# Two-layer graph message passing with gated, normalised node updates

A Trainium2 kernel in raw Bass, and a series of changes to it. Each change is traced through the code, then its result is given.

The kernel runs five phases separated by `next_phase`: node projection, then edge messages and node updates for each of two layers. Nodes and edges are cut into 49 groups of 512 rows, and `walk` runs the stages of each engine at a fixed group offset, with most buffers split into two halves by group parity. In a node-update phase SP loads the two partial sums and the old features, Pool adds and scales the sums into `total` and, in layer 0, `y`, ACT forms squares or gates and square roots, and DVE gates or scales, adds and normalises into `x1`. In layer 0 PE also transposes `x1` for the next projection. Each hand-over and each reuse of a half is ordered by counting semaphores, which `g.done(layer)` and `g.uses(layer)` turn into wait values.

## The inputs

The reference program's inputs, by name, type and shape:

~~~text
x: float32 [25000, 160]
src: int32 [25000]
dst: int32 [25000]
edge_attr_4: float32 [25000, 4]
edge_attr_64: float32 [25000, 64]
edge_attr_8: float32 [25000, 8]
node_vec1: float32 [25000, 1]
L0_gnn_W1_0: float32 [64, 64]
L0_gnn_W1_1: float32 [32, 32]
L0_gnn_Wfc1: float32 [8, 64]
L0_gnn_Wfc2: float32 [64, 64]
L0_gnn_Wfc3: float32 [64, 224]
L0_gnn_W2_0: float32 [96, 64]
L0_gnn_W2_1: float32 [128, 32]
L0_gnn_Wsc0: float32 [64, 64]
L0_gnn_Wsc1: float32 [32, 32]
L0_gnn_g0: float32 [64]
L0_gnn_g1: float32 [32]
L1_gnn_lin1_ws: float32 [64, 64]
L1_gnn_lin1_wv: float32 [32, 32]
L1_gnn_fc_w1: float32 [64, 64]
L1_gnn_fc_w2: float32 [64, 224]
L1_gnn_sc_ws: float32 [64, 96]
L1_gnn_sc_wv: float32 [32, 32]
L1_gnn_lin2_ws: float32 [96, 96]
L1_gnn_lin2_wv: float32 [128, 32]
~~~

## The kernel

This version passes the check below. Parts that the changes do not touch are left out, as marked.

~~~python
from contextlib import ExitStack
import concourse.bass as bass
import concourse.mybir as mybir
from concourse.alu_op_type import AluOpType as ALU
ACT = mybir.ActivationFunctionType
F32 = mybir.dt.float32
I32 = mybir.dt.int32
AX_X = mybir.AxisListType.X
P = 128
TILES = 4
ROWS = P * TILES
N_NODES = 25000
GROUPS = -(-N_NODES // ROWS)
N_PAD = GROUPS * ROWS
COLS = GROUPS * TILES
TABLES = 2
S_IN, V_IN, XYZ = 64, 32, 3
V3 = V_IN * XYZ
F_IN = S_IN + V3
HID = 64
W_ALL = 2 * S_IN + 3 * V_IN
OUT_S = (64, 96)
ATTR = (8, 64)
SLOT = 256
BANK = 512
EPS = 1e-5
NEIGHBOURS = 16.0
HIDDEN_SCALE = (ATTR[0] ** -0.5, ATTR[1] ** -0.5)
def _columns(widths):
    at, out = 0, {}
    for name, n in widths:
        out[name] = (at, at + n)
        at += n
    return out, at
WEIGHT_COLS, WEIGHT_WIDTH = _columns([
# ... lines 36 to 39 left out
class Group:
    def __init__(self, half, parity):
        self.half, self.parity = half, parity
        self.index = 2 * half + parity
        self.static = isinstance(half, int)
        self.reuses = not (self.static and half <= 0)
        self.is_first = self.static and self.index == 0
        self.is_last = self.static and self.index == GROUPS - 1
    def at(self, offset):
        halves, parity = divmod(self.parity + offset, 2)
        g = Group(self.half + halves, parity)
        return None if g.static and not 0 <= g.index < GROUPS else g
    def done(self, layer=0):
        return layer * GROUPS + self.index + 1
    def uses(self, layer=0):
        return layer * ((GROUPS + 1 - self.parity) // 2) + self.half + 1
def walk(eng, *stages):
    def step(g):
        for offset, stage in stages:
            if g.at(offset) is not None:
                stage(g.at(offset))
    for first in range(-max(offset for offset, _ in stages), 4):
        step(Group(first // 2, first % 2))
    with eng.Fori(2, GROUPS // 2) as i:
        step(Group(i, 0))
        step(Group(i, 1))
    for last in range(GROUPS - 1, GROUPS - min(0, min(offset for offset, _ in stages))):
        step(Group(last // 2, last % 2))
def build(nc, t, out):
    ctx = ExitStack()
    with ctx:
        def sb(name, shape, dt=F32):
            return ctx.enter_context(nc.sbuf_tensor(name, shape, dt))
        def ps(name, shape):
            return ctx.enter_context(nc.psum_tensor(name, shape, F32))
        def sem(name):
            return ctx.enter_context(nc.semaphore(name))
        def sem2(name):
            return [sem(f"{name}{b}") for b in range(2)]
        def dram(name, shape):
            return nc.dram_tensor(name, shape, F32).ap()
        h_tab = [dram("h_tab0", (N_PAD, F_IN)), dram("h_tab1", (N_PAD, F_IN))]
        ACC_W = [OUT_S[0] + V3, OUT_S[1] + V3]
        acc_tab = [[dram(f"acc_tab{l}{k}", (N_PAD + P, ACC_W[l])) for k in range(TABLES)] for l in range(2)]
        x1_tab = dram("x1_tab", (N_PAD, F_IN))
        def rows(tab, g):
            r0 = g.index * ROWS
            return tab[bass.ds(r0, ROWS), :].rearrange("(p j) f -> p (j f)", j=TILES)
        W = sb("W", [P, WEIGHT_WIDTH])
# ... lines 89 to 105 left out
        def weight(name, p0, p1):
            c0, c1 = WEIGHT_COLS[name]
            return W[p0:p1, c0:c1]
        idx_row = sb("idx_row", [P, 2, ROWS], I32)
        xs = sb("xs", [S_IN, 2, ROWS])
        xv = sb("xv", [V3, 2, ROWS])
        sc_sb = sb("sc_sb", [P, 2, TILES, ACC_W[1]])
        h_sb = sb("h_sb", [P, 2, TILES, F_IN])
        junk = sb("junk", [P, TILES, P])
        hg = sb("hg", [P, 2, TILES, F_IN])
        attr = sb("attr", [HID, 2, ROWS])
        hidden = sb("hidden", [P, ROWS])
        U = sb("U", [P, 2, TILES, 288])
# ... lines 119 to 122 left out
        pw_sb = sb("pw_sb", [P, TILES, V_IN])
        spread = sb("spread", [P, TILES, V3])
        msg = sb("msg", [P, TILES, ACC_W[1]])
        merged = sb("merged", [P, 2, TILES, ACC_W[1]])
        accs = sb("accs", [P, 2, TABLES, TILES * ACC_W[1]])
        xin = sb("xin", [P, 2, TILES, F_IN])
        y = sb("y", [P, 2, TILES, F_IN])
        total = sb("total", [P, 2, TILES, ACC_W[1]])
        sq = sb("sq", [P, TILES, F_IN])
        ms = sb("ms", [P, 2, 2, TILES])
        rms = sb("rms", [P, 2, 2, TILES])
        stats = sb("stats", [P, TILES, 6])
        mv = sb("mv", [P, TILES, 2])
        std = sb("std", [P, TILES])
        x1 = sb("x1", [P, 2, TILES, F_IN])
        psum = ps("psum", [P, 8 * BANK])
        consts_ready, weights_in, weights_zero, weights_ready = (
            sem("consts_ready"), sem("weights_in"), sem("weights_zero"), sem("weights_ready"))
        tables_in = sem("tables_in")
        idx_float, phase_end = sem("idx_float"), sem("phase_end")
        xT_in, idx_row_in = sem2("xT_in"), sem2("idx_row_in")
        node_mm, sc_evac, h_evac = sem("node_mm"), sem("sc_evac"), sem("h_evac")
        sc_out, h_out, zero_out = sem2("sc_out"), sem2("h_out"), sem("zero_out")
        counted, to_dump_ready = sem("counted"), sem("to_dump_ready")
        attr_in, hg_in = sem2("attr_in"), sem2("hg_in")
        h1_mm, h1_act, h2_mm, h2_act, w_mm = (sem("h1_mm"), sem("h1_act"), sem("h2_mm"), sem("h2_act"), sem("w_mm"))
# ... lines 149 to 156 left out
        sig = sb("sig", [P, TILES, OUT_S[1]])
        sq_ready, rms_ready, std_ready = sem("sq_ready"), sem("rms_ready"), sem("std_ready")
        ms_ready, var_ready, x1_ready = sem("ms_ready"), sem("var_ready"), sem("x1_ready")
        x1_tr, x1T_ready = sem("x1_tr"), sem("x1T_ready")
        total_sum, total_ready, sig_ready, gated = sem("total_sum"), sem("total_ready"), sem("sig_ready"), sem("gated")
        scaled, y_sum, bn_done, inverse_rms, inverse_std = (
            sem("scaled"), sem("y_sum"), sem("bn_done"), sem("inverse_rms"), sem("inverse_std"))
        ENGINES = 5
        def next_phase(eng, k):
            eng.drain().then_inc(phase_end, 1)
            eng.wait_ge(phase_end, ENGINES * k)
        waits_held = sem("waits_held")
        def hold(eng):
            eng.sem_inc(waits_held, 1)
        def blocks(name, p0, c0, src):
            first = WEIGHT_COLS[name][0]
            return [(W[p0 + V_IN * c:p0 + V_IN * (c + 1), first + c0 + V_IN * c:first + c0 + V_IN * (c + 1)], src)
                    for c in range(XYZ)]
        def part(name, p0, p1, c0, c1, src):
            first = WEIGHT_COLS[name][0]
            return [(W[p0:p1, first + c0:first + c1], src)]
# ... lines 178 to 197 left out
            def cols(name, a, b):
                c = WEIGHT_COLS[name][0]
                return (c + a, c + b)
# ... lines 201 to 210 left out
        def node_psum(base, j, a, b):
            return psum[:, (base + j) * BANK + a:(base + j) * BANK + b]
        def node_psum4(base, a, b):
            return psum[:, base * BANK:(base + TILES) * BANK].rearrange("p (j c) -> p j c", j=TILES)[:, :, a:b]
        H1_PS = psum[0:HID, 0:BANK]
        H2_PS = psum[HID:P, 0:BANK]
        W_PS = psum[:, BANK:3 * BANK].rearrange("p (j c) -> p j c", c=SLOT)
        T_PS = [psum[:, 3 * BANK:4 * BANK], psum[:, 4 * BANK:5 * BANK]]
        O_PS = psum[:, 5 * BANK:7 * BANK].rearrange("p (j c) -> p j c", c=SLOT)
        M_PS = psum[:, 7 * BANK:8 * BANK].rearrange("p (j c) -> p j c", c=SLOT)
        CHUNKS = ((0, 128), (128, 256), (256, 352))
        block = ctx.enter_context(nc.Block())
        @block.sync
        def _(sp):
            for k in range(2):
                sp.dma_start(idx_i[k][:], t[("src", "dst")[k] + "_cols"][:]).then_inc(tables_in, 16)
            sp.dma_start(sh[:], t["sh"].rearrange("p (c k) -> p c k", k=5)).then_inc(tables_in, 16)
            sp.dma_start(node_a[:], t["node_a"]).then_inc(tables_in, 16)
            sp.dma_start(gain[:], t["gain"].partition_broadcast(P)).then_inc(tables_in, 16)
            sp.wait_ge(weights_zero, 1)
            for dst, src in weight_dmas:
                sp.dma_start(dst, src).then_inc(weights_in, 16)
            def load_nodes(g):
                b = g.parity
                if g.reuses:
                    sp.wait_ge(node_mm, g.done() - 2)
                sp.dma_start(xs[:, b, :], t["xT"][g.index, 0:S_IN, :]).then_inc(xT_in[b], 16)
                sp.dma_start(xv[:, b, :], t["xT"][g.index, S_IN:F_IN, :]).then_inc(xT_in[b], 16)
            walk(sp, (0, load_nodes))
            next_phase(sp, 1)
            def load_edges(layer):
                k_add = ("src", "dst")[layer] + "_rows"
                def step(g):
                    b = g.parity
                    if g.reuses:
                        sp.wait_ge(h1_mm, g.done(layer) - 2)
                        sp.wait_ge(same_ready, g.done(layer) - 2)
                    sp.dma_start(attr[0:ATTR[layer], b, :], t[f"attrT{layer}"][g.index]).then_inc(attr_in[b], 16)
                    sp.dma_start(idx_row[:, b, :], t[k_add][g.index, :].partition_broadcast(P)).then_inc(attr_in[b], 16)
                    if layer == 0:
                        for k in range(1, TABLES):
                            sp.dma_start(rows(acc_tab[1][k], g), zeros[:, 0:TILES * ACC_W[1]]).then_inc(zero1_out, 16)
                walk(sp, (0, step))
            def load_sums(layer, x_src):
                w = ACC_W[layer]
                def step(g):
                    b = g.parity
                    if g.reuses:
                        sp.wait_ge(total_sum, g.done(layer) - 2)
                        sp.wait_ge(y_sum, g.done(layer) - 2)
                    for k in range(TABLES):
                        sp.dma_start(accs[:, b, k, 0:TILES * w], rows(acc_tab[layer][k], g)).then_inc(acc_in[b], 16)
                    sp.dma_start(xin[:, b, :, :].rearrange("p j f -> p (j f)"), rows(x_src, g)).then_inc(x_in[b], 16)
                walk(sp, (0, step))
            load_edges(0)
            sp.wait_ge(zero1_out, 16 * GROUPS * (TABLES - 1))
            next_phase(sp, 2)
            load_sums(0, t["x"])
            next_phase(sp, 3)
            load_edges(1)
            next_phase(sp, 4)
            load_sums(1, x1_tab)
            next_phase(sp, 5)
        @block.gpsimd
        def _(pool):
            pool.memset(W[:], 0.0).then_inc(weights_zero, 1)
            pool.memset(ident[:], 0.0).then_inc(consts_ready, 1)
            pool.memset(before[:], 1.0).then_inc(consts_ready, 1)
            pool.memset(eps[:], EPS).then_inc(consts_ready, 1)
            pool.memset(zeros[:], 0.0).then_inc(consts_ready, 1)
            pool.iota(dump_row[:], pattern=[[0, 1]], base=N_PAD, channel_multiplier=1,
# ... lines 282 to 288 left out
            def edges(layer):
                gather_by = idx_i[1 - layer]
                w = ACC_W[layer]
                def indices(g):
                    b = g.parity
                    if g.reuses:
                        pool.wait_ge(prod_ready, g.done(layer) - 2)
                        pool.wait_ge(u_ready, g.done(layer) - 2)
                    pool.tensor_copy(read_now[:, b, :], gather_by[:, bass.ds(g.index * TILES, TILES)]) \
                        .then_inc(read_now_ready, 1)
                    pool.wait_ge(read_now_ready, g.done(layer))
                    hold(pool)
                def gather(g, tiles):
                    b = g.parity
                    for j in tiles:
                        pool.indirect_dma_start(
                            out=hg[:, b, j, :], out_offset=None, in_=h_tab[layer][:, :],
                            in_offset=bass.IndirectOffsetOnAxis(ap=read_now[:, b, j:j + 1], axis=0)) \
                            .then_inc(hg_in[b], 16)
                def scatter(g, q):
                    b = g.parity
                    pool.wait_ge(add_now_ready, g.done(layer))
                    pool.wait_ge(merged_half, 2 * (g.done(layer) - 1) + q + 1)
                    hold(pool)
                    for j in range(2 * q, 2 * q + 2):
                        k = j % TABLES
                        before_this = layer * COLS // TABLES + g.index * (TILES // TABLES) + j // TABLES
                        if not g.static or before_this:
                            pool.wait_ge(added[k], 16 * before_this)
                            hold(pool)
                        pool.indirect_dma_start(
                            out=acc_tab[layer][k][:, :],
                            out_offset=bass.IndirectOffsetOnAxis(ap=add_now[:, b, j:j + 1], axis=0),
                            in_=merged[:, b, j, 0:w], in_offset=None, compute_op=ALU.add).then_inc(added[k], 16)
                walk(pool, (1, indices), (1, lambda g: gather(g, (0, 1))), (-2, lambda g: scatter(g, 0)),
                     (1, lambda g: gather(g, (2, 3))), (-2, lambda g: scatter(g, 1)))
                for k in range(TABLES):
                    pool.wait_ge(added[k], 16 * (layer + 1) * COLS // TABLES)
            def totals(layer):
                w = ACC_W[layer]
                def step(g):
                    b, n = g.parity, g.done(layer)
                    pool.wait_ge(acc_in[b], 16 * TABLES * g.uses(layer))
                    if g.reuses:
                        if layer == 0:
                            pool.wait_ge(sq_ready, n - 2)
                            pool.wait_ge(x1_ready, n - 2)
                        else:
                            pool.wait_ge(gated, g.done() - 2)
                    tot = total[:, b].rearrange("p j f -> p (j f)")[:, 0:TILES * w]
                    pool.tensor_tensor(tot, accs[:, b, 0, 0:TILES * w], accs[:, b, 1, 0:TILES * w], ALU.add) \
                        .then_inc(total_sum, 1)
                    pool.wait_ge(total_sum, n)
                    tot = tot.rearrange("p (j f) -> p j f", j=TILES)
                    if layer == 0:
                        factor = gain[:].unsqueeze(1).broadcast_to([P, TILES, w])
                    else:
                        factor = node_a[:, bass.ds(g.index * TILES, TILES)].unsqueeze(2).broadcast_to([P, TILES, w])
                    pool.tensor_tensor(y[:, b] if layer == 0 else tot, tot, factor, ALU.mult).then_inc(total_ready, 1)
                walk(pool, (0, step))
            edges(0)
            next_phase(pool, 2)
            totals(0)
            next_phase(pool, 3)
            edges(1)
            next_phase(pool, 4)
            totals(1)
            next_phase(pool, 5)
        @block.scalar
        def _(act):
            act.wait_ge(consts_ready, 7)
            for l in range(2):
                for k in range(TABLES):
                    act.dma_start(acc_tab[l][k][N_PAD:N_PAD + P, :], zeros[:, 0:ACC_W[l]]).then_inc(zero_out, 16)
            def project_out(layer, g, base):
                b, w = g.parity, ACC_W[layer]
                act.wait_ge(node_mm, g.done(layer))
                if g.reuses:
                    act.wait_ge(sc_out[b], 16 * (g.uses(layer) - 1))
                sc_buf = sc_sb[:, b].rearrange("p j f -> p (j f)")[:, 0:TILES * w]
                act.activation(sc_buf.rearrange("p (j f) -> p j f", j=TILES), node_psum4(base, S_IN, S_IN + w),
                               ACT.Copy).then_inc(sc_evac, 1)
                act.wait_ge(sc_evac, g.done(layer))
                act.dma_start(rows(acc_tab[layer][0], g), sc_buf).then_inc(sc_out[b], 16)
                if layer == 0:
                    for k in range(1, TABLES):
                        act.dma_start(rows(acc_tab[0][k], g), zeros[:, 0:TILES * w]).then_inc(zero_out, 16)
            def features_out(layer, g):
                b = g.parity
                act.wait_ge(h_evac, g.done(layer))
                act.dma_start(rows(h_tab[layer], g), h_sb[:, b].rearrange("p j f -> p (j f)")).then_inc(h_out[b], 16)
            def stores_landed(layer):
                for b in range(2):
                    last = (layer + 1) * ((GROUPS + 1 - b) // 2)
                    act.wait_ge(sc_out[b], 16 * last)
                    act.wait_ge(h_out[b], 16 * last)
                act.wait_ge(zero_out, 16 * (2 * TABLES + GROUPS * (TABLES - 1)))
            walk(act, (0, lambda g: project_out(0, g, TILES * g.parity)), (-1, lambda g: features_out(0, g)))
            stores_landed(0)
            next_phase(act, 1)
            def edges(layer):
                os_, w = OUT_S[layer], ACC_W[layer]
                def first_silu(g):
                    n = g.done(layer)
                    act.wait_ge(h1_mm, n)
                    act.activation(hidden[0:HID, :], H1_PS, ACT.Silu, scale=HIDDEN_SCALE[layer]).then_inc(h1_act, 1)
                def second_silu(g):
                    act.wait_ge(h2_mm, g.done(0))
                    act.activation(hidden[HID:P, :], H2_PS, ACT.Silu, scale=HID ** -0.5).then_inc(h2_act, 1)
                def turned_out(g, c):
                    n3 = 3 * (g.done(layer) - 1) + c + 1
                    n_rows = CHUNKS[c][1] - CHUNKS[c][0]
                    act.wait_ge(prod_tr, n3)
                    act.activation(prodT[0:n_rows, c, :], T_PS[c % 2][0:n_rows, :], ACT.Copy).then_inc(prodT_ready, 1)
                def merged_out(g):
                    b = g.parity
                    if g.reuses:
                        for k in range(TABLES):
                            base = layer * COLS // TABLES
                            act.wait_ge(added[k], 16 * (base + (g.index - 1) * (TILES // TABLES)))
                    for q in range(2):
                        act.wait_ge(merge_mm, 2 * (g.done(layer) - 1) + q + 1)
                        act.activation(merged[:, b, 2 * q:2 * q + 2, 0:w], M_PS[:, :, 0:w], ACT.Copy) \
                            .then_inc(merged_half, 1)
                def message_out(g):
                    n = g.done(layer)
                    act.wait_ge(out_mm, n)
                    if not g.is_first:
                        act.wait_ge(spread_ready, n - 1)
                    act.activation(pw_sb[:], O_PS[:, :, 0:V_IN], ACT.Copy).then_inc(pw_ready, 1)
                    if not g.is_first:
                        act.wait_ge(merge_mm, 2 * (n - 1))
                    act.activation(msg[:, :, 0:os_], O_PS[:, :, V_IN:V_IN + os_], ACT.Copy).then_inc(s_ready, 1)
                walk(act, (1, first_silu), (0, lambda g: turned_out(g, 0)), (0, lambda g: turned_out(g, 1)),
                     (0, lambda g: turned_out(g, 2)), *[(1, second_silu)] * (1 - layer), (-1, merged_out),
                     (0, message_out))
            edges(0)
            next_phase(act, 2)
            def squares(g):
                act.wait_ge(total_sum, g.done())
                if not g.is_first:
                    act.wait_ge(ms_ready, g.done() - 1)
                act.activation(sq[:].rearrange("p j f -> p (j f)"),
                               total[:, g.parity].rearrange("p j f -> p (j f)")[:, 0:TILES * F_IN],
                               ACT.Square).then_inc(sq_ready, 1)
            def root_mean_squares(g):
                b = g.parity
                act.wait_ge(ms_ready, g.done())
                for k, n_channels in enumerate((S_IN, V_IN)):
                    act.activation(rms[:, b, k, :], ms[:, b, k, :], ACT.Sqrt, bias=eps[:, 0:1],
                                   scale=1.0 / n_channels).then_inc(rms_ready, 1)
            def deviation(layer, g):
                act.wait_ge(var_ready, g.done(layer))
                act.activation(std[:], mv[:, :, 1], ACT.Sqrt, bias=eps[:, 0:1], scale=1.0).then_inc(std_ready, 1)
            def store_nodes(layer, g):
                act.wait_ge(x1_ready, g.done(layer))
                dst = x1_tab if layer == 0 else out
                act.dma_start(rows(dst, g), x1[:, g.parity].rearrange("p j f -> p (j f)")).then_inc(x1_out[g.parity], 16)
            def turned_nodes(g):
                act.wait_ge(x1_tr, g.done())
                act.activation(xs[:, 0, :], psum[0:S_IN, 0:BANK], ACT.Copy).then_inc(x1T_ready, 1)
                act.activation(xv[:, 0, :], psum[0:V3, BANK:2 * BANK], ACT.Copy).then_inc(x1T_ready, 1)
            walk(act, (-1, lambda g: deviation(0, g)), (1, squares), (-1, lambda g: store_nodes(0, g)),
                 (-1, turned_nodes), (1, root_mean_squares), (-1, lambda g: project_out(1, g, 2)),
                 (-2, lambda g: features_out(1, g)))
            stores_landed(1)
            for b in range(2):
                act.wait_ge(x1_out[b], 16 * ((GROUPS + 1 - b) // 2))
            next_phase(act, 3)
            edges(1)
            next_phase(act, 4)
            def gates(g):
                act.wait_ge(total_ready, g.done(1))
                if not g.is_first:
                    act.wait_ge(gated, g.done() - 1)
                act.activation(sig[:], total[:, g.parity, :, 0:OUT_S[1]], ACT.Sigmoid).then_inc(sig_ready, 1)
            walk(act, (-1, lambda g: deviation(1, g)), (1, gates), (-1, lambda g: store_nodes(1, g)))
            for b in range(2):
                act.wait_ge(x1_out[b], 16 * 2 * ((GROUPS + 1 - b) // 2))
            next_phase(act, 5)
        @block.vector
        def _(dve):
            dve.wait_ge(weights_in, 16 * len(weight_dmas))
            for (c0, c1), f in scales:
                dve.tensor_scalar(W[:, c0:c1], W[:, c0:c1], f, None, ALU.mult).then_inc(weights_ready, 1)
            dve.wait_ge(tables_in, 16 * 5)
            dve.wait_ge(consts_ready, 7)
            for k in range(2):
                dve.tensor_copy(idx_f[k][:], idx_i[k][:]).then_inc(idx_float, 1)
            dve.wait_ge(idx_float, 2)
            def node_features(g):
                b = g.parity
                dve.wait_ge(node_mm, g.done())
                if g.reuses:
                    dve.wait_ge(h_out[b], 16 * (g.uses() - 1))
                dve.wait_ge(sc_evac, g.done())
                dve.tensor_copy(h_sb[:, b, :, 0:S_IN], node_psum4(TILES * b, 0, S_IN))
                dve.tensor_copy(h_sb[:, b, :, S_IN:F_IN], node_psum4(TILES * b, S_IN + ACC_W[0], F_IN + ACC_W[0])) \
                    .then_inc(h_evac, 1)
            walk(dve, (0, node_features))
            for k in range(2):
                dve.tensor_scalar(to_dump[:, k], idx_f[k][:], -1.0, dump_row[:, 0:1], ALU.mult, ALU.add) \
                    .then_inc(to_dump_ready, 1)
            dve.wait_ge(to_dump_ready, 2)
            next_phase(dve, 1)
            def edges(layer):
                os_, w = OUT_S[layer], ACC_W[layer]
                def edge_sh(g, k, n, width):
                    v = sh[:, bass.ds(g.index * TILES, TILES), k:k + n]
                    return v.unsqueeze(3).broadcast_to([P, TILES, n, width])
                def directions(g):
                    b, n = g.parity, g.done(layer)
                    s, v = hg[:, b, :, 0:S_IN], hg[:, b, :, S_IN:F_IN].rearrange("p j (c u) -> p j c u", c=XYZ)
                    cross = U[:, b, :, 192:288].rearrange("p j (c u) -> p j c u", c=XYZ)
                    other = crossed[:].rearrange("p j (c u) -> p j c u", c=XYZ)
                    dve.wait_ge(hg_in[b], 16 * TILES * g.uses(layer))
                    dve.tensor_tensor(U[:, b, :, 0:F_IN], hg[:, b], edge_sh(g, 0, 1, F_IN)[:, :, 0, :], ALU.mult)
                    dve.tensor_tensor(cross[:, :, 0:2], v[:, :, 1:3], edge_sh(g, 3, 2, V_IN), ALU.mult)
                    dve.tensor_tensor(cross[:, :, 2:3], v[:, :, 0:1], edge_sh(g, 2, 1, V_IN), ALU.mult)
# ... lines 508 to 515 left out
                    dot = U[:, b, :, 160:192]
                    dve.tensor_tensor(dot, other[:, :, 0], other[:, :, 1], ALU.add).then_inc(u_dot, 1)
                    dve.wait_ge(u_dot, 4 * n)
                    dve.tensor_tensor(dot, dot, other[:, :, 2], ALU.add).then_inc(u_ready, 1)
                def same_rows(g):
                    b, n = g.parity, g.done(layer)
# ... lines 522 to 555 left out
                    def spread_w(c0):
                        return W_PS[:, :, c0:c0 + V_IN].unsqueeze(2).broadcast_to([P, TILES, XYZ, V_IN])
                    def xyz(ap):
                        return ap.rearrange("p j (c u) -> p j c u", c=XYZ)
# ... lines 560 to 564 left out
                def messages(g):
                    n = g.done(layer)
                    dve.wait_ge(pw_ready, n)
                    pw = pw_sb[:].unsqueeze(2).broadcast_to([P, TILES, XYZ, V_IN])
                    dve.tensor_tensor(spread[:].rearrange("p j (c u) -> p j c u", c=XYZ), pw,
                                      edge_sh(g, 1, 3, V_IN), ALU.mult).then_inc(spread_ready, 1)
                    dve.wait_ge(spread_ready, n)
                    dve.wait_ge(s_ready, n)
                    if not g.is_first:
                        dve.wait_ge(merge_mm, 2 * (n - 1))
                    dve.tensor_tensor(msg[:, :, os_:w], O_PS[:, :, V_IN + os_:V_IN + w], spread[:], ALU.add) \
                        .then_inc(msg_ready, 1)
                walk(dve, (0, products), (-1, messages), (-1, rows_to_add), (1, directions), (1, same_rows))
            edges(0)
            next_phase(dve, 2)
            def sum_squares(g):
                b = g.parity
                dve.wait_ge(sq_ready, g.done())
                dve.tensor_reduce(ms[:, b, 0, :], sq[:, :, 0:S_IN], AX_X, ALU.add)
                dve.tensor_reduce(ms[:, b, 1, :], sq[:, :, S_IN:F_IN], AX_X, ALU.add).then_inc(ms_ready, 1)
            def invert_rms(g):
                dve.wait_ge(rms_ready, 2 * g.done())
                dve.reciprocal(rms[:, g.parity], rms[:, g.parity]).then_inc(inverse_rms, 1)
            def scale_by_rms(g):
                b = g.parity
                dve.wait_ge(inverse_rms, g.done())
                dve.wait_ge(total_ready, g.done())
                for k, (a, c) in enumerate(((0, S_IN), (S_IN, F_IN))):
                    dve.tensor_tensor(y[:, b, :, a:c], y[:, b, :, a:c],
                                      rms[:, b, k, :].unsqueeze(2).broadcast_to([P, TILES, c - a]), ALU.mult) \
                        .then_inc(scaled, 1)
            def gate(g):
                b, n = g.parity, g.done(1)
                dve.wait_ge(total_ready, n)
                dve.wait_ge(sig_ready, n - GROUPS)
                dve.tensor_tensor(y[:, b, :, 0:S_IN], total[:, b, :, 0:S_IN], sig[:, :, 0:S_IN], ALU.mult)
                gates = sig[:, :, S_IN:OUT_S[1]].unsqueeze(2).broadcast_to([P, TILES, XYZ, V_IN])
                dve.tensor_tensor(y[:, b, :, S_IN:F_IN].rearrange("p j (c u) -> p j c u", c=XYZ),
                                  total[:, b, :, OUT_S[1]:ACC_W[1]].rearrange("p j (c u) -> p j c u", c=XYZ),
                                  gates, ALU.mult).then_inc(gated, 1)
            def add_and_moments(layer, g):
                b, n = g.parity, g.done(layer)
                dve.wait_ge(gated if layer else scaled, n - GROUPS if layer else 2 * n)
                dve.wait_ge(x_in[b], 16 * g.uses(layer))
                dve.tensor_tensor(y[:, b], y[:, b], xin[:, b], ALU.add).then_inc(y_sum, 1)
                dve.wait_ge(y_sum, n)
                for j in range(TILES):
                    last = dve.bn_stats(stats[:, j, :], y[:, b, j, :])
                last.then_inc(bn_done, 1)
                if layer or not g.is_first:
                    dve.wait_ge(x1_ready, n - 1)
                dve.wait_ge(bn_done, n)
                hold(dve)
                for j in range(TILES):
                    last = dve.bn_aggr(mv[:, j, :], stats[:, j, :])
                last.then_inc(var_ready, 1)
            def normalise(layer, g):
                b, n = g.parity, g.done(layer)
                dve.wait_ge(std_ready, n)
                dve.reciprocal(std[:], std[:]).then_inc(inverse_std, 1)
                dve.wait_ge(inverse_std, n)
                if layer or g.reuses:
                    dve.wait_ge(x1_out[b], 16 * (g.uses(layer) - 1))
                for j in range(TILES):
                    last = dve.tensor_scalar(x1[:, b, j, :], y[:, b, j, :], mv[:, j, 0:1], std[:, j:j + 1],
                                             ALU.subtract, ALU.mult)
                last.then_inc(x1_ready, 1)
            def features1(g):
                b = g.parity
                dve.wait_ge(node_mm, g.done(1))
                dve.wait_ge(sc_evac, g.done(1))
                dve.wait_ge(h_out[b], 16 * (g.uses(1) - 1))
                a = node_a[:, bass.ds(g.index * TILES, TILES)].unsqueeze(2)
                dve.tensor_tensor(h_sb[:, b, :, 0:S_IN], node_psum4(2, 0, S_IN),
                                  a.broadcast_to([P, TILES, S_IN]), ALU.mult)
                dve.tensor_tensor(h_sb[:, b, :, S_IN:F_IN], node_psum4(2, S_IN + ACC_W[1], F_IN + ACC_W[1]),
                                  a.broadcast_to([P, TILES, V3]), ALU.mult).then_inc(h_evac, 1)
            walk(dve, (0, invert_rms), (-1, lambda g: normalise(0, g)), (0, scale_by_rms), (1, sum_squares),
                 (0, lambda g: add_and_moments(0, g)), (-2, features1))
            next_phase(dve, 3)
            edges(1)
            next_phase(dve, 4)
            walk(dve, (-1, lambda g: normalise(1, g)), (0, gate), (0, lambda g: add_and_moments(1, g)))
            next_phase(dve, 5)
        @block.tensor
        def _(pe):
            pe.wait_ge(weights_ready, len(scales))
            def project(layer, base, b, last_sem):
                os_, w = OUT_S[layer], ACC_W[layer]
                ws, wv = weight(f"node_s{layer}", 0, S_IN), weight(f"node_v{layer}", 0, V3)
                for j in range(TILES):
                    s, v = xs[:, b, j * P:(j + 1) * P], xv[:, b, j * P:(j + 1) * P]
                    pe.matmul(node_psum(base, j, 0, S_IN + os_), s, ws, start=True, stop=True)
                    last = pe.matmul(node_psum(base, j, S_IN + os_, w + F_IN), v, wv, start=True, stop=True)
                last.then_inc(last_sem, 1)
            def nodes_in(g):
                b = g.parity
                pe.wait_ge(xT_in[b], 32 * g.uses())
                if g.reuses:
                    pe.wait_ge(sc_evac, g.done() - 2)
                    pe.wait_ge(h_evac, g.done() - 2)
                project(0, TILES * b, b, node_mm)
            walk(pe, (0, nodes_in))
            next_phase(pe, 1)
            def edges(layer):
                os_, w = OUT_S[layer], ACC_W[layer]
                k1 = ATTR[layer]
                h0 = HID * (1 - layer)
                def hidden1(g):
                    b, n = g.parity, g.done(layer)
                    pe.wait_ge(attr_in[b], 32 * g.uses(layer))
                    hold(pe)
                    pe.matmul(H1_PS, weight(f"fc1_{layer}", 0, k1), attr[0:k1, b, :], start=True, stop=True) \
                        .then_inc(h1_mm, 1)
                def hidden2(g):
                    pe.wait_ge(h1_act, g.done(0))
                    hold(pe)
                    pe.matmul(H2_PS, weight("fc2_0", 0, HID), hidden[0:HID, :], start=True, stop=True).then_inc(h2_mm, 1)
                def edge_weights(g):
                    n = g.done(layer)
                    pe.wait_ge(h1_act if layer else h2_act, n)
                    for j in range(TILES):
                        last = pe.matmul(W_PS[:, j, 0:W_ALL], hidden[h0:h0 + HID, j * P:(j + 1) * P],
                                         weight(f"edge_w{layer}", h0, h0 + HID), start=True, stop=True)
                    last.then_inc(w_mm, 1)
                def turn(g, c):
                    n = g.done(layer)
                    c0, c1 = CHUNKS[c]
                    if c == 2:
                        pe.wait_ge(prod_ready, n)
                        pe.wait_ge(prodT_ready, 3 * (n - 1) + 1)
                    else:
                        pe.wait_ge(prod_part, 2 * (n - 1) + c + 1)
                    for j in range(TILES):
                        last = pe.transpose(T_PS[c % 2][0:c1 - c0, j * P:(j + 1) * P], prod[:, j, c0:c1], ident[:])
                    last.then_inc(prod_tr, 1)
                def project_messages(g):
                    n = g.done(layer)
# ... lines 703 to 706 left out
                    for j in range(TILES):
                        def pT(c, n_rows):
                            return prodT[0:n_rows, c, j * P:(j + 1) * P]
# ... lines 710 to 713 left out
                        last = pe.matmul(O_PS[:, j, V_IN + os_:V_IN + w], pT(2, V3), weight(f"outC{layer}", 0, V3),
                                         start=False, stop=True, skip_group_check=True)
                    last.then_inc(out_mm, 1)
                def merge(g):
                    b, n = g.parity, g.done(layer)
                    pe.wait_ge(same_ready, n)
                    pe.wait_ge(msg_ready, n)
                    pe.wait_ge(s_ready, n)
                    for q in range(2):
                        if q or not g.is_first:
                            pe.wait_ge(merged_half, 2 * (n - 1) + q)
                        for r in range(2):
                            j = 2 * q + r
                            last = pe.matmul(M_PS[:, r, 0:w], same[:, b, j, :], msg[:, j, 0:w], start=True, stop=True)
                        last.then_inc(merge_mm, 1)
                walk(pe, (1, hidden1), (0, lambda g: turn(g, 0)), (0, lambda g: turn(g, 1)), (0, lambda g: turn(g, 2)),
                     *[(1, hidden2)] * (1 - layer), (-1, merge), (1, edge_weights), (0, project_messages))
            edges(0)
            next_phase(pe, 2)
            def nodes_turn(g):
                b, n = g.parity, g.done(0)
                pe.wait_ge(x1_ready, n)
                hold(pe)
                for j in range(TILES):
                    pe.transpose(psum[0:S_IN, j * P:(j + 1) * P], x1[:, b, j, 0:S_IN], ident[:])
                    last = pe.transpose(psum[0:V3, BANK + j * P:BANK + (j + 1) * P], x1[:, b, j, S_IN:F_IN], ident[:])
                last.then_inc(x1_tr, 1)
                pe.wait_ge(x1T_ready, 2 * n)
                if not g.is_first:
# ... lines 743 to 750 left out
INS = ("x", "xT", "src_cols", "dst_cols", "src_rows", "dst_rows", "sh", "node_a", "attrT0", "attrT1", "gain",
       "sc_s0", "sc_v0", "lin_s0", "lin_v0", "fc1_0", "fc2_0", "fc_w0", "out_s0", "out_v0",
       "sc_s1", "sc_v1", "lin_s1", "lin_v1", "fc1_1", "fc_w1", "out_s1", "out_v1")
def kernel(x, src, dst, edge_attr_4, edge_attr_64, edge_attr_8, node_vec1, L0_gnn_W1_0, L0_gnn_W1_1, L0_gnn_Wfc1,
# ... lines 755 to 761 left out
    def padded(a, fill=0):
        return np.pad(np.asarray(a), ((0, extra),) + ((0, 0),) * (a.ndim - 1), constant_values=fill)
    def by_component(a):
        v = a[:, S_IN:].reshape(-1, V_IN, XYZ).transpose(0, 2, 1).reshape(-1, V3)
        return np.concatenate([a[:, :S_IN], v], 1)
    def columns(a):
        return a.reshape((COLS, P) + a.shape[1:]).swapaxes(0, 1).reshape(P, -1)
# ... lines 769 to 789 left out
    for name in INS:
        a = np.ascontiguousarray(v[name])
        arrays["in_" + name] = a
        aps[name] = nc.dram_tensor("in_" + name, a.shape, mybir.dt.from_np(a.dtype), kind="ExternalInput").ap()
    out = nc.dram_tensor("out_nodes", (N_PAD, F_IN), F32, kind="ExternalOutput").ap()
# ... lines 795 to 799 left out
~~~

## The check

Each version is built for the chip and then run in the instruction-level simulator with its race detector on. The run must end, and the outputs must be finite and agree with the reference within bounds. A version can fail by a data race (a PSUM bank conflict among them), a semaphore race, a deadlock, NaN or inf, wrong values, a read of memory that it has not written, or a refusal by the build. The simulator fills memory that was never written with NaN and refuses most reads of bytes that still belong to an earlier tile.

## Change 1, to the kernel above

~~~diff
--- before.py
+++ after.py
@@ -462,7 +462,7 @@
                 if not g.is_first:
                     act.wait_ge(gated, g.done() - 1)
                 act.activation(sig[:], total[:, g.parity, :, 0:OUT_S[1]], ACT.Sigmoid).then_inc(sig_ready, 1)
-            walk(act, (-1, lambda g: deviation(1, g)), (1, gates), (-1, lambda g: store_nodes(1, g)))
+            walk(act, (-1, lambda g: deviation(1, g)), (1, gates), (-2, lambda g: store_nodes(1, g)))
             for b in range(2):
                 act.wait_ge(x1_out[b], 16 * 2 * ((GROUPS + 1 - b) // 2))
             next_phase(act, 5)
@@ -482,8 +482,8 @@
                 if g.reuses:
                     dve.wait_ge(h_out[b], 16 * (g.uses() - 1))
                 dve.wait_ge(sc_evac, g.done())
-                dve.tensor_copy(h_sb[:, b, :, 0:S_IN], node_psum4(TILES * b, 0, S_IN))
-                dve.tensor_copy(h_sb[:, b, :, S_IN:F_IN], node_psum4(TILES * b, S_IN + ACC_W[0], F_IN + ACC_W[0])) \
+                dve.tensor_copy(h_sb[:, b, :, 0:P], node_psum4(TILES * b, 0, P))
+                dve.tensor_copy(h_sb[:, b, :, P:F_IN], node_psum4(TILES * b, P + ACC_W[0], F_IN + ACC_W[0])) \
                     .then_inc(h_evac, 1)
             walk(dve, (0, node_features))
             for k in range(2):
@@ -597,6 +597,8 @@
                 b, n = g.parity, g.done(1)
                 dve.wait_ge(total_ready, n)
                 dve.wait_ge(sig_ready, n - GROUPS)
+                if g.reuses:
+                    dve.wait_ge(x1_ready, n - 2)
                 dve.tensor_tensor(y[:, b, :, 0:S_IN], total[:, b, :, 0:S_IN], sig[:, :, 0:S_IN], ALU.mult)
                 gates = sig[:, :, S_IN:OUT_S[1]].unsqueeze(2).broadcast_to([P, TILES, XYZ, V_IN])
                 dve.tensor_tensor(y[:, b, :, S_IN:F_IN].rearrange("p j (c u) -> p j c u", c=XYZ),
~~~

The change moves `store_nodes(1, g)` one group later in the scalar walk, splits the `node_features` copies at column `P` instead of `S_IN`, and adds a wait on `x1_ready` to `gate`. Two things are to be checked: whether `normalise` still gets the `x1_out` counts it waits for, and whether every column of `h_sb` is copied from the columns of `node_psum4` that hold its feature.

`normalise` in layer 1 waits for `16 * (g.uses(layer) - 1)` on `x1_out[b]`, so a group needs the store two groups earlier. At vector step s it handles group s-1 and needs the store of s-3. The scalar walk, now at offset -2, issues that store at step s-1, behind `gates` of s, which waits for `gated` of s-1; the store's own wait is for an `x1_ready` raised at vector step s-2. The walk runs on to step 50, so group 48 is stored too and the final waits for 800 and 768 are met.

In layer 0 `os_` is 64 and `w` is 160. `project` writes columns 0:128 from the scalars and 128:320 from the vectors. `project_out` takes `S_IN, S_IN + w`, columns 64:224, as the self-connection, which leaves the vector features at 224:320.

The new first copy puts columns 0:128 into `h_sb[:, b, :, 0:P]`, so `h_sb` columns 64:128 hold self-connection values. The second copies 288:320 correctly, and 224:288 are copied nowhere. `directions` reads `S_IN:F_IN` as three components of 32, so two of three are finite but wrong.

Verdict: it gives wrong values.

Result: the version gave wrong values.

~~~text
output 0 (25000, 160): relative error 3.777e-01 (under 2e-2 is asked for); farthest at (905, 4): -3.230773448944092 for 2.41634202003479
~~~

## Change 2, to the kernel above

~~~diff
--- before.py
+++ after.py
@@ -132,8 +132,8 @@
         ms = sb("ms", [P, 2, 2, TILES])
         rms = sb("rms", [P, 2, 2, TILES])
         stats = sb("stats", [P, TILES, 6])
-        mv = sb("mv", [P, TILES, 2])
-        std = sb("std", [P, TILES])
+        mv = sb("mv", [P, 2, TILES, 2])
+        std = sb("std", [P, 2, TILES])
         x1 = sb("x1", [P, 2, TILES, F_IN])
         psum = ps("psum", [P, 8 * BANK])
         consts_ready, weights_in, weights_zero, weights_ready = (
@@ -332,13 +332,14 @@
                     if g.reuses:
                         if layer == 0:
                             pool.wait_ge(sq_ready, n - 2)
-                            pool.wait_ge(x1_ready, n - 2)
                         else:
                             pool.wait_ge(gated, g.done() - 2)
                     tot = total[:, b].rearrange("p j f -> p (j f)")[:, 0:TILES * w]
                     pool.tensor_tensor(tot, accs[:, b, 0, 0:TILES * w], accs[:, b, 1, 0:TILES * w], ALU.add) \
                         .then_inc(total_sum, 1)
                     pool.wait_ge(total_sum, n)
+                    if layer == 0 and g.reuses:
+                        pool.wait_ge(x1_ready, n - 2)
                     tot = tot.rearrange("p (j f) -> p j f", j=TILES)
                     if layer == 0:
                         factor = gain[:].unsqueeze(1).broadcast_to([P, TILES, w])
@@ -439,7 +440,7 @@
                                    scale=1.0 / n_channels).then_inc(rms_ready, 1)
             def deviation(layer, g):
                 act.wait_ge(var_ready, g.done(layer))
-                act.activation(std[:], mv[:, :, 1], ACT.Sqrt, bias=eps[:, 0:1], scale=1.0).then_inc(std_ready, 1)
+                act.activation(std[:, g.parity], mv[:, g.parity, :, 1], ACT.Sqrt, bias=eps[:, 0:1], scale=1.0).then_inc(std_ready, 1)
             def store_nodes(layer, g):
                 act.wait_ge(x1_ready, g.done(layer))
                 dst = x1_tab if layer == 0 else out
@@ -448,9 +449,9 @@
                 act.wait_ge(x1_tr, g.done())
                 act.activation(xs[:, 0, :], psum[0:S_IN, 0:BANK], ACT.Copy).then_inc(x1T_ready, 1)
                 act.activation(xv[:, 0, :], psum[0:V3, BANK:2 * BANK], ACT.Copy).then_inc(x1T_ready, 1)
-            walk(act, (-1, lambda g: deviation(0, g)), (1, squares), (-1, lambda g: store_nodes(0, g)),
-                 (-1, turned_nodes), (1, root_mean_squares), (-1, lambda g: project_out(1, g, 2)),
-                 (-2, lambda g: features_out(1, g)))
+            walk(act, (-1, lambda g: deviation(0, g)), (1, squares), (-2, lambda g: store_nodes(0, g)),
+                 (-2, turned_nodes), (1, root_mean_squares), (-3, lambda g: project_out(1, g, 2)),
+                 (-3, lambda g: features_out(1, g)))
             stores_landed(1)
             for b in range(2):
                 act.wait_ge(x1_out[b], 16 * ((GROUPS + 1 - b) // 2))
@@ -462,7 +463,7 @@
                 if not g.is_first:
                     act.wait_ge(gated, g.done() - 1)
                 act.activation(sig[:], total[:, g.parity, :, 0:OUT_S[1]], ACT.Sigmoid).then_inc(sig_ready, 1)
-            walk(act, (-1, lambda g: deviation(1, g)), (1, gates), (-1, lambda g: store_nodes(1, g)))
+            walk(act, (-1, lambda g: deviation(1, g)), (1, gates), (-2, lambda g: store_nodes(1, g)))
             for b in range(2):
                 act.wait_ge(x1_out[b], 16 * 2 * ((GROUPS + 1 - b) // 2))
             next_phase(act, 5)
@@ -597,6 +598,8 @@
                 b, n = g.parity, g.done(1)
                 dve.wait_ge(total_ready, n)
                 dve.wait_ge(sig_ready, n - GROUPS)
+                if g.reuses:
+                    dve.wait_ge(x1_ready, n - 2)
                 dve.tensor_tensor(y[:, b, :, 0:S_IN], total[:, b, :, 0:S_IN], sig[:, :, 0:S_IN], ALU.mult)
                 gates = sig[:, :, S_IN:OUT_S[1]].unsqueeze(2).broadcast_to([P, TILES, XYZ, V_IN])
                 dve.tensor_tensor(y[:, b, :, S_IN:F_IN].rearrange("p j (c u) -> p j c u", c=XYZ),
@@ -611,22 +614,20 @@
                 for j in range(TILES):
                     last = dve.bn_stats(stats[:, j, :], y[:, b, j, :])
                 last.then_inc(bn_done, 1)
-                if layer or not g.is_first:
-                    dve.wait_ge(x1_ready, n - 1)
                 dve.wait_ge(bn_done, n)
                 hold(dve)
                 for j in range(TILES):
-                    last = dve.bn_aggr(mv[:, j, :], stats[:, j, :])
+                    last = dve.bn_aggr(mv[:, b, j, :], stats[:, j, :])
                 last.then_inc(var_ready, 1)
             def normalise(layer, g):
                 b, n = g.parity, g.done(layer)
                 dve.wait_ge(std_ready, n)
-                dve.reciprocal(std[:], std[:]).then_inc(inverse_std, 1)
+                dve.reciprocal(std[:, b], std[:, b]).then_inc(inverse_std, 1)
                 dve.wait_ge(inverse_std, n)
                 if layer or g.reuses:
                     dve.wait_ge(x1_out[b], 16 * (g.uses(layer) - 1))
                 for j in range(TILES):
-                    last = dve.tensor_scalar(x1[:, b, j, :], y[:, b, j, :], mv[:, j, 0:1], std[:, j:j + 1],
+                    last = dve.tensor_scalar(x1[:, b, j, :], y[:, b, j, :], mv[:, b, j, 0:1], std[:, b, j:j + 1],
                                              ALU.subtract, ALU.mult)
                 last.then_inc(x1_ready, 1)
             def features1(g):
@@ -639,12 +640,12 @@
                                   a.broadcast_to([P, TILES, S_IN]), ALU.mult)
                 dve.tensor_tensor(h_sb[:, b, :, S_IN:F_IN], node_psum4(2, S_IN + ACC_W[1], F_IN + ACC_W[1]),
                                   a.broadcast_to([P, TILES, V3]), ALU.mult).then_inc(h_evac, 1)
-            walk(dve, (0, invert_rms), (-1, lambda g: normalise(0, g)), (0, scale_by_rms), (1, sum_squares),
-                 (0, lambda g: add_and_moments(0, g)), (-2, features1))
+            walk(dve, (0, invert_rms), (1, sum_squares), (0, scale_by_rms), (-3, features1),
+                 (0, lambda g: add_and_moments(0, g)), (-1, lambda g: normalise(0, g)))
             next_phase(dve, 3)
             edges(1)
             next_phase(dve, 4)
-            walk(dve, (-1, lambda g: normalise(1, g)), (0, gate), (0, lambda g: add_and_moments(1, g)))
+            walk(dve, (0, gate), (0, lambda g: add_and_moments(1, g)), (-1, lambda g: normalise(1, g)))
             next_phase(dve, 5)
         @block.tensor
         def _(pe):
~~~

The change doubles `mv` and `std` by parity, shifts later stages of the scalar and vector walks, and moves, adds or drops waits on `x1_ready`. Two things are to be checked: whether the reordered layer-0 stages form no cycle of waits among the engines, and whether `normalise` overwrites a half of `x1` only after the store and the transposes in `nodes_turn` have read it.

At step s the layer-0 vector walk runs `sum_squares` for group s+1, then `scale_by_rms` and `add_and_moments` for s, and `normalise` for s-1 last. `sum_squares` needs `squares` of s+1, hence the Pool add of s+1. In front of that add stands the multiply of s, which waits for `x1_ready` of s-2, raised at the end of vector step s-1. The table loads for s+1 need `y_sum` of s-1, from the same step. The `x1_ready` wait of s+1 now follows its add. `features1` for s-3 needs `project_out`, placed after `root_mean_squares` of s+1, whose `ms_ready` came earlier in the vector step. On PE, `nodes_turn` of s-2 waits first for `x1_ready` of s-2, from vector step s-1, and `turned_nodes` of s-2 follows in scalar step s. Each of these waits points backwards.

`normalise` of group m waits for `x1_out[b]`, so the store of m-2 has landed, and for `std_ready` from `deviation` at scalar step m+1. `turned_nodes` of m-2 sits in scalar step m and has waited for `x1_tr`, raised by the last of eight transposes. The Trainium skill's page "TensorE: Matmul & The Clock Gate" states that matmuls complete in program order, so all eight have read `x1`. The halves of `mv` and `std` that group m writes were last read by `normalise` of m-2, at vector step m-1, ahead of `add_and_moments` of m.

Verdict: it passes the check.

Result: the version passed the check.

## Change 3, to the kernel above

~~~diff
--- before.py
+++ after.py
@@ -597,6 +597,8 @@
                 b, n = g.parity, g.done(1)
                 dve.wait_ge(total_ready, n)
                 dve.wait_ge(sig_ready, n - GROUPS)
+                if g.reuses:
+                    dve.wait_ge(x1_ready, n - 2)
                 dve.tensor_tensor(y[:, b, :, 0:S_IN], total[:, b, :, 0:S_IN], sig[:, :, 0:S_IN], ALU.mult)
                 gates = sig[:, :, S_IN:OUT_S[1]].unsqueeze(2).broadcast_to([P, TILES, XYZ, V_IN])
                 dve.tensor_tensor(y[:, b, :, S_IN:F_IN].rearrange("p j (c u) -> p j c u", c=XYZ),
@@ -611,8 +613,6 @@
                 for j in range(TILES):
                     last = dve.bn_stats(stats[:, j, :], y[:, b, j, :])
                 last.then_inc(bn_done, 1)
-                if layer or not g.is_first:
-                    dve.wait_ge(x1_ready, n - 1)
                 dve.wait_ge(bn_done, n)
                 hold(dve)
                 for j in range(TILES):
~~~

The change removes the wait on `x1_ready` at `n - 1` from `add_and_moments` and adds one at `n - 2` to `gate`. Two things are to be checked: whether `bn_aggr` and `deviation` overwrite the single `mv` and `std` only after `normalise` of the previous group has read them, and whether `gate` overwrites a half of `y` only after `normalise` has read it.

Both vector walks place `normalise` at offset -1 ahead of `add_and_moments` at offset 0. So at step s the four `tensor_scalar` of group s-1, which read `mv` and `std`, are queued before the `bn_stats` of group s. `bn_aggr` still stands behind `dve.wait_ge(bn_done, n)`, and the last `bn_stats` of group s raises that count to `n`. The Trainium skill's page "PSUM — Partial Sum Buffer" calls the VectorE queue strict FIFO, so when that later instruction has completed the four reads are over. `deviation` writes `std` only after `var_ready`, which the last `bn_aggr` raises. Both single buffers are kept without the removed wait.

In layer 1 `n` is 49 + s + 1, and `x1_ready` rises once per `normalise`. The new wait at `n - 2` therefore asks for `normalise` of group s-2, the reader of the same half of `y`. That stage ran at vector step s-1, so the wait cannot block its own producer. Groups 0 and 1 skip it, and there `next_phase` with its `drain` separates the layers.

Verdict: it passes the check.

Result: the version passed the check.

## Change 4, on top of change 2

~~~diff
--- before.py
+++ after.py
@@ -332,6 +332,7 @@
                     if g.reuses:
                         if layer == 0:
                             pool.wait_ge(sq_ready, n - 2)
+                            pool.wait_ge(x1_ready, n - 2)
                         else:
                             pool.wait_ge(gated, g.done() - 2)
                     tot = total[:, b].rearrange("p j f -> p (j f)")[:, 0:TILES * w]
~~~

The change adds, in layer 0 of `totals`, a wait on `x1_ready` at `n - 2` before the add that writes `total`, keeping the later one. Two things are to be checked: whether a half of `total` is overwritten only after its readers have finished, and whether the `normalise` that raises `x1_ready` can run without first needing the `total_sum` that this add raises.

A half of `total` is read in layer 0 by `squares` and by the multiply in `totals`. Before the add rewrites it, Pool waits for `sq_ready` at `n - 2`, which covers `squares` two groups back. The new `x1_ready` count comes from `normalise`, which follows `scale_by_rms` and its wait on that group's `total_ready`, so the multiply has read the half too. The first place holds.

Group 2 is the first with `g.reuses`. Its `n` is 3, so its add waits for `x1_ready` at 1 before it can raise `total_sum` from 2 to 3. The first `x1_ready` comes from `normalise` of group 0, which the vector walk runs last in step 1. Ahead of it in that step stands `sum_squares` of group 2, which waits for `sq_ready` at 3; groups 0 and 1 have given 2. The third comes from `squares` of group 2, which waits for `total_sum` at 3.

The circle closes: the add waits for `normalise`, `normalise` stands behind `sum_squares`, `sum_squares` waits for `squares`, and `squares` waits for the add.

Verdict: it deadlocks.

Result: the version deadlocked.

~~~text
DeadlockException: Deadlock detected!
simulate(): machine quiescent with 8 timeline(s) still parked — deadlock:
  Core 0: PL waits for DVE, DVE waits for ACT, ACT waits for PL.
  The program has branches, so an instruction said to be still to come may never run.
  Core 0: PL is stuck at I-789 (TensorTensor, kernel.py:339): x1_ready (Sem161) is 0 and must be >= 1. DVE I-2730 (TensorScalarPtr, kernel.py:631) would add 1, but comes 20 instructions after I-2704, where DVE is stuck; 13 more instructions would add to it.
  Core 0: DVE is stuck at I-2704 (TensorReduce, kernel.py:585): sq_ready (Sem156) is 2 and must be >= 3. ACT I-1626 (Activation, kernel.py:433) would add 1, but comes 1 instruction after I-1625, where ACT is stuck; 4 more instructions would add to it.
[cut]
~~~

## Change 5, on top of change 3

~~~diff
--- before.py
+++ after.py
@@ -597,8 +597,6 @@
                 b, n = g.parity, g.done(1)
                 dve.wait_ge(total_ready, n)
                 dve.wait_ge(sig_ready, n - GROUPS)
-                if g.reuses:
-                    dve.wait_ge(x1_ready, n - 2)
                 dve.tensor_tensor(y[:, b, :, 0:S_IN], total[:, b, :, 0:S_IN], sig[:, :, 0:S_IN], ALU.mult)
                 gates = sig[:, :, S_IN:OUT_S[1]].unsqueeze(2).broadcast_to([P, TILES, XYZ, V_IN])
                 dve.tensor_tensor(y[:, b, :, S_IN:F_IN].rearrange("p j (c u) -> p j c u", c=XYZ),
~~~

The change removes from `gate` its wait on `x1_ready` at `n - 2`, and `add_and_moments` has no such wait either. Two things are to be checked: whether `gate` writes a half of `y` only after `normalise` two groups earlier has read it, and whether the remaining waits keep `mv` and `std` intact until `normalise` has used them.

In layer 1 the vector walk runs `normalise` of group s-1, then `gate` and `add_and_moments` of group s. For `gate` of group 2 the earlier reader of that half of `y` is `normalise` of group 0, in step 1. Between them the same queue holds `add_and_moments` of group 1 with `dve.wait_ge(bn_done, n)` at 51, and `normalise` of group 1 with `dve.wait_ge(inverse_std, n)`. Both counts are raised by DVE instructions queued after the four `tensor_scalar` of group 0. Under the strict FIFO that the Trainium skill's page "PSUM — Partial Sum Buffer" gives for VectorE, those reads are complete when `gate` writes `y`. In layer 0 Pool writes `y`, and it still has its own `pool.wait_ge(x1_ready, n - 2)`.

`mv` is written by `bn_aggr` of group s, behind the `bn_done` wait that the last `bn_stats` of group s meets. `normalise` of group s-1 is queued before that `bn_stats`, so its reads of `mv` and `std` are over. `deviation` rewrites `std` only after `var_ready`, raised by the last `bn_aggr`.

Verdict: it passes the check.

Result: the version passed the check.
